# A change to a kernel

A Trainium2 kernel in raw Bass. Each change is traced through the code before it is run; then its result is given, and at the end why.

## The inputs

The reference program's inputs, by name, type and shape:

~~~text
L0_attn_hidden_states: float32 [4, 1024, 256]
L0_attn_ln_weight: float32 [256]
L0_attn_in_proj_w: float32 [1216, 256]
L0_attn_conv_w: float32 [640, 4]
L0_attn_conv_b: float32 [640]
L0_attn_dt_bias: float32 [64]
L0_attn_A_log: float32 [64]
L0_attn_D: float32 [64]
L0_attn_norm_weight: float32 [512]
L0_attn_out_proj_w: float32 [256, 512]
L0_ffn_gate_w: float32 [64, 256]
L0_ffn_experts_w1: float32 [64, 176, 256]
L0_ffn_experts_w2: float32 [64, 256, 176]
L0_ffn_shared_gate_up: float32 [704, 256]
L0_ffn_shared_down: float32 [256, 352]
~~~

## The kernel

This version passes the check below. Parts that the changes do not touch are left out, as marked.

~~~python
import numpy as np
import concourse.bass as bass
from concourse import mybir
from contextlib import ExitStack, contextmanager
F32 = mybir.dt.float32
ALU = mybir.AluOpType
ACT = mybir.ActivationFunctionType
B, T, H = 4, 1024, 256
CI, NS, NH, P = 512, 64, 64, 8
TAPS, CH = 4, 32
EPS = 1e-5
TILE = 128
NT = B * T // TILE
HALF = TILE // 2
# ... lines 15 to 18 left out
CT = TILE // CH
HQ = 4
HG = NH // HQ
GT = 4
NG = NT // GT
NE, EI, TOPK = 64, 176, 6
EK = EI // 2
SI = 2 * EI
SB = -(-SI // 128)
REGION = B * T
ROW = H + 3 * TOPK
PAGE = GT * TILE
PAGES = NE + B * T * TOPK // PAGE
FILL = PAGES * PAGE // (4 * NT)
# ... lines 33 to 36 left out
LEAD = 4
SLOTS = 8
def done(n, back=0):
    return n + 1 + LEAD - back
def wait_alone(eng, sem, value, passed):
    eng.wait_ge(sem, value)
    eng.sem_inc(passed, 1)
@contextmanager
def loop_semaphores(nc, names):
    with ExitStack() as ctx:
        sems = {name: ctx.enter_context(nc.semaphore(name)) for name in names.split()}
        with nc.Block() as block:
            @block.vector
            def _(dve):
                for s in sems.values():
                    dve.sem_inc(s, LEAD)
        yield sems
        with nc.Block() as block:
            @block.vector
# ... lines 56 to 64 stand in the diff
    NQ = NT // QT
    W = QT * NH
# ... lines 67 to 73 stand in the diff
        s = {name: once("p1_" + name) for name in names.split()}
        x_loaded = [once(f"p1_x_loaded{q}") for q in range(X)]
        xin = sb("p1_x", [128, X, GT, H])
        xl = sb("p1_xl", [128, 2, GT, H])
# ... lines 78 to 90 stand in the diff
        def group(a, g):
            return a[:, g * GT:(g + 1) * GT]
        @block.sync
        def _(sp):
            def load(g):
                if g >= X:
                    sp.wait_ge(s["normed"], g - X + 1)
                sp.dma_start(xin[:, g % X], group(x_tiles, g)).then_inc(x_loaded[g % X], 16)
            for g in range(X):
                load(g)
            for name in late:
                sp.dma_start(c[name][:], src[name]).then_inc(s["late_loaded"], 16)
            for g in range(X, NG):
# ... lines 104 to 111 stand in the diff
                q = g % 2
                dve.wait_ge(x_loaded[g % X], 16 * (g // X + 1))
                if g >= 2:
                    dve.wait_ge(s["normed"], g - 1)
                for t in range(GT):
                    last = nc.vector.bn_stats(st[:, q, t, :], xin[:, g % X, t, :])
# ... lines 118 to 126 left out
            def biases(g):
# ... lines 128 to 132 left out
                nc.vector.scalar_tensor_tensor(group(res["nbias"], g), mv[:, q, :, 0], -1.0, group(res["rstd"], g),
                                               ALU.mult, ALU.mult).then_inc(s["kept_stats"], 1)
            def add_bias(g):
                dve.wait_ge(s["dt_done"], g + 1)
                nc.vector.tensor_tensor(group(res["dt"], g), ps_dt[g % 2][:],
                                        c["dt_bias"][:, None, :].to_broadcast([128, GT, NH]),
# ... lines 139 to 142 left out
            def softplus(n):
# ... lines 144 to 153 left out
                nc.vector.scalar_tensor_tensor(res["dA"][:, n * QT:(n + 1) * QT, :], res["dt"][:, n * QT:(n + 1) * QT, :], -1.0,
                                               c["a_log"][:, None, :].to_broadcast([128, QT, NH]),
                                               ALU.mult, ALU.mult).then_inc(s["dA"], 1)
            def fold_dt(n):
                z = piece("dt", n)
                dve.wait_ge(s["exps0"], n + 1)
                nc.vector.scalar_tensor_tensor(piece("to_end", n), piece("to_end", n), 0.25, z, ALU.mult, ALU.mult)\
                    .then_inc(s["states_dt"], 1)
                dve.wait_ge(s["dA"], n + 1)
# ... lines 163 to 170 left out
                        last = nc.vector.tensor_scalar(c["w_dt"][:, k, :], c["w_dt"][:, k, :], c["ln_w"][:, k:k + 1], None,
                                                       ALU.mult)
# ... lines 173 to 191 left out
        def _(pool):
# ... lines 193 to 207 left out
            for g in range(NG):
                powers(g)
                if g == 2:
                    pool.wait_ge(s["late_loaded"], 16 * len(late))
# ... lines 212 to 215 left out
                if g >= 4:
                    b = g - 4
                    nc.gpsimd.tensor_scalar(c["w_out"][:, b, :], c["w_out"][:, b, :], c["norm_w"][:, b:b + 1], None, ALU.mult)
                    last = nc.gpsimd.tensor_scalar(kept["skip_diag"][:, b, :], c["ident"][:], c["skip"][:, b:b + 1], 0.5,
# ... lines 220 to 222 left out
        def _(act):
            def norm(g):
# ... lines 225 to 228 left out
                for t in range(GT):
                    last = nc.scalar.activation(xl[:, q, t, :], xin[:, g % X, t, :], ACT.Identity,
                                                bias=small[:, q, 3, t:t + 1], scale=small[:, q, 2, t:t + 1])
                last.then_inc(s["normed"], 1)
            def keep_xT(g):
                for k in range(KH):
                    act.wait_ge(s["turned"], KH * g + k + 1)
                    nc.scalar.activation(group(res["tokT"], g)[:, :, k, :],
                                         ps_turn[(KH * g + k) % 3][:].rearrange("p (a b) -> p a b", a=GT), ACT.Copy)                        .then_inc(s["kept_xT"], 1)
# ... lines 238 to 241 left out
                nc.scalar.activation(e[:, n], e[:, n], ACT.Exp, scale=-1.0).then_inc(s["small_exp"], 1)
            def log(n):
                act.wait_ge(s["one_more"], n + 1)
                nc.scalar.activation(lg[:, n], u[:, n], ACT.Ln).then_inc(s["log"], 1)
            def decay_exps(n):
# ... lines 247 to 257 stand in the diff
                if g < NG:
                    norm(g)
                if g == 0:
                    act.wait_ge(s["early_loaded"], 16 * len(early))
                    nc.scalar.activation(c["a_log"][:], c["a_log"][:], ACT.Exp).then_inc(s["a_exp"], 1)
                if 1 <= g < NG + 1:
# ... lines 264 to 275 left out
        def _(pe):
            def turn(g):
# ... lines 278 to 281 left out
                for k in range(KH):
# ... lines 283 to 285 left out
                    for t in range(GT):
                        last = nc.tensor.transpose(ps_turn[i % 3][:, t * TILE:(t + 1) * TILE],
                                                   xl[:, q, t, k * 128:(k + 1) * 128], c["ident"][:])
                    last.then_inc(s["turned"], 1)
            def dt(g):
# ... lines 291 to 294 left out
                for t in range(GT):
                    for k in range(KH):
                        last = nc.tensor.matmul(ps_dt[g % 2][:, t, :], res["tokT"][:, g * GT + t, k, :], c["w_dt"][:, k, :],
                                                start=(k == 0), stop=(k == KH - 1))
                last.then_inc(s["dt_done"], 1)
            def decay_sums(n):
                pe.wait_ge(s["dA"], n + 1)
                for k, name in enumerate(("later", "whole0", "whole1")):
                    i = 3 * n + k
# ... lines 304 to 317 stand in the diff
                if 1 <= g < NG + 1:
                    dt(g - 1)
                if g in (7, 8):
                    decay_sums(g - 7)
# ... lines 322 to 333 stand in the diff
            return ctx.enter_context(nc.sbuf_tensor(name, shape, F32))
        def bank(name):
            return ctx.enter_context(nc.psum_tensor(name, [128, 512], F32))
        xw = kept["xw"]
        acc = sb("acc", [128, NB, 2, HALF])
        th = sb("th", [128, NB, TILE])
        cv = sb("cv", [128, 2, NB, 2, HALF])
        gate = sb("gate", [128, 2, CI])
        gth = gate
        cx = kept["cx"]
# ... lines 344 to 355 stand in the diff
        ysq = et
        skip_diag = kept["skip_diag"]
        xin = sb("xin", [128, 2, H])
        xl = sb("xl", [128, 2, H])
        small = sb("small", [128, 2, 4])
        pa, pb, pc, pd, pg, ph = (bank(f"bank_{k}") for k in ("xbc", "bc", "out", "x", "diag", "off"))
        ring = [bank("ring0"), bank("ring1")]
        parts = (range(0, 2), range(2, NB))
        projected = [pa[:, 0:128], pa[:, 128:256], pb[:, 128:256], pb[:, 256:384], pb[:, 0:128]]
        cb = pb[:, 0:TILE].rearrange("p (b j l) -> p b j l", b=2, j=2)
        off = ph[:].rearrange("p (k b j l) -> p k b j l", k=XB, b=2, j=2)
# ... lines 367 to 380 stand in the diff
            def tokens(n):
                return [res["tokT"][:, bass.ds(n, 1), k, :].rearrange("p a b -> p (a b)") for k in range(KH)]
            def project_xbc(n, part):
                xt = tokens(n)
                pe.wait_ge(s[("gate", "cb_masked")[part]], done(n, 1))
                for b in parts[part]:
                    for k in range(KH):
                        last = nc.tensor.matmul(projected[b], c["w_xbc"][:, k, b * 128:(b + 1) * 128], xt[k],
                                                start=(k == 0), stop=(k == KH - 1))
                last.then_inc(s[("proj_x0", "proj_xbc")[part]], 1)
            def project_gate(n):
                xt = tokens(n)
                pe.wait_ge(s["tap0"], done(n))
                for b in range(XB):
                    for k in range(KH):
                        last = nc.tensor.matmul(pa[:, b * 128:(b + 1) * 128], c["w_gate"][:, k, b * 128:(b + 1) * 128],
                                                xt[k], start=(k == 0), stop=(k == KH - 1))
                last.then_inc(s["proj_gate"], 1)
            def turn(n, q):
                xbc = cv[:, q].rearrange("p a b c -> p a (b c)")
                pe.wait_ge(s["xbc"], done(n))
                nc.tensor.transpose(pb[:, 0:128], xbc[:, XB, :], c["ident"][:]).then_inc(s["turned_bc"], 1)
                pe.wait_ge(s["e_exp"], done(n, 1))
                for b in range(XB):
                    last = nc.tensor.transpose(pd[:, b * 128:(b + 1) * 128], xbc[:, b, :], c["ident"][:])
                last.then_inc(s["turned_x"], 1)
            def c_times_b(n, q):
                pe.wait_ge(s["moved_bc"], done(n))
                pe.wait_ge(s["b_kept"], done(n))
                for j in range(2):
# ... lines 411 to 431 stand in the diff
                pe.wait_ge(s["spread"], done(n))
                pe.wait_ge(s["y_both"], done(n, 1))
                if 0 in chunks:
                    for b in range(XB):
                        nc.tensor.matmul(pg[:, 128 * b:128 * b + 128], skip_diag[:, b, :], xbc[:, b, :],
                                         start=(b == 0), stop=False)
                for ch in chunks:
                    pe.wait_ge(s[f"m{ch}"], done(n))
                    for g in range(HG):
                        last = nc.tensor.matmul(pg[32 * (g % 4):32 * (g % 4) + 32,
                                                   128 * (g // 4) + CH * ch:128 * (g // 4) + CH * ch + CH],
                                                xbd[:, q, ch, g, :], m[:, q, ch, g, :], start=False,
                                                stop=(ch == CT - 1 and g >= HG - 4))
                if CT - 1 in chunks:
                    last.then_inc(s["y_diag"], 1)
            def states(n, q, j):
# ... lines 448 to 456 left out
                for b in range(2):
                    ch, rows = 2 * b + j, slice(CH * (2 * b + j), CH * (2 * b + j) + CH)
                    last = nc.tensor.matmul(ring[j][NS * b:NS * b + NS, :], bn[rows, q, :], xdec[rows, q, :],
                                            start=True, stop=True)
                last.then_inc(s[f"s{j}"], 1)
            def project_out(n, q):
                pe.wait_ge(s["y_gated"], done(n))
                pe.wait_ge(s["attn"], done(n, 1))
                for b in range(XB):
                    last = nc.tensor.matmul(pc[:, 0:H], y[:, q, b * 128:(b + 1) * 128], c["w_out"][:, b, :],
                                            start=(b == 0), stop=(b == XB - 1))
                pe.wait_ge(s["y_sq"], done(n))
                for b in range(XB):
# ... lines 470 to 483 stand in the diff
                within_chunks(n, q, (2, 3))
                if ahead > 0:
                    turn(n + 1, 1 - q)
                states(n, q, 0)
                if ahead > 0:
                    c_times_b(n + 1, 1 - q)
                if ahead > 1:
                    project_xbc(n + 2, 0)
                states(n, q, 1)
            project_xbc(0, 0)
            project_xbc(0, 1)
            project_gate(0)
# ... lines 496 to 507 stand in the diff
            def newest_tap(n, q):
                act.wait_ge(s["taps_halo"], done(n, 2))
                act.wait_ge(s["xbc"], done(n, 1))
                for blocks, ready, sem in zip(parts, ("proj_x0", "proj_xbc"), ("tap0", "tap1")):
                    act.wait_ge(s[ready], done(n))
                    for b in blocks:
                        src = projected[b].rearrange("p (a t) -> p a t", a=2)
                        nc.scalar.activation(xw[:, q, b, :, TAPS - 1:], src, ACT.Copy)
                        last = nc.scalar.activation(acc[:, b], src, ACT.Identity,
                                                    bias=c["conv_b"][:, b:b + 1], scale=c["conv_w"][:, b, TAPS - 1:TAPS])
# ... lines 518 to 526 left out
            def keep_b(n, q):
                act.wait_ge(s["turned_bc"], done(n))
                act.wait_ge(s["s1"], done(n, 2))
                nc.scalar.activation(bn[:, q], pb[:, 0:NS], ACT.Copy).then_inc(s["b_kept"], 1)
            def chunk_exps(n, chunks):
                for ch in chunks:
                    act.wait_ge(s[f"d{ch}"], done(n))
                    nc.scalar.activation(ring[ch % 2][:], ring[ch % 2][:], ACT.Exp).then_inc(s[f"e{ch}"], 1)
            def spread(n, q):
                act.wait_ge(s["x_dt"], done(n))
                act.wait_ge(s["y_diag"], done(n, 2))
                for ch in range(CT):
                    for h in range(HQ):
                        src = xdt[CH * ch:CH * ch + CH, q, :].rearrange("p (g h c) -> p g h c", h=HQ, c=P)[:, :, h, :]
                        last = nc.scalar.activation(xbd[CH * h:CH * h + CH, q, ch, :, P * h:P * h + P], src, ACT.Copy)
                last.then_inc(s["spread"], 1)
            def token_exps(n, q):
                act.wait_ge(s["e_sum"], done(n))
                act.wait_ge(s["out_done"], done(n, 2))
                nc.scalar.activation(et[:, q], pd[:], ACT.Exp).then_inc(s["e_exp"], 1)
            def layer_input(n, q, it):
                act.wait_ge(s[f"x_loaded{q}"], 16 * it + 16 + LEAD)
                act.wait_ge(s["attn"], done(n, 2))
                nc.scalar.activation(xl[:, q], xin[:, q], ACT.Identity, bias=res["nbias"][:, bass.ds(n, 1)],
                                     scale=res["rstd"][:, bass.ds(n, 1)]).then_inc(s["xl"], 1)
# ... lines 552 to 554 left out
            def tile_round(n, q, it, ahead=2):
                token_exps(n, q)
                chunk_exps(n, (2, 3))
                if ahead > 0:
                    conv_tanh(n + 1)
                    gate_tanh(n + 1, 1 - q)
                    keep_b(n + 1, 1 - q)
                    spread(n + 1, 1 - q)
                layer_input(n, q, it)
                if ahead > 1:
                    newest_tap(n + 2, q)
                if ahead > 0:
                    chunk_exps(n + 1, (0, 1))
                squares(n, q)
# ... lines 569 to 572 left out
            spread(0, 0)
            newest_tap(1, 1)
            chunk_exps(0, (0, 1))
            tile_round(0, 0, 0)
            with act.Fori(0, NT // 2 - 2) as it:
                tile_round(2 * it + 1, 1, it)
                tile_round(2 * it + 2, 0, it + 1)
            for n in range(NT - 3, NT):
# ... lines 581 to 610 stand in the diff
                sems = (("tap0", "tap0_older0", "tap0_older1", "conv0"), ("tap1", "tap1_older0", "tap1_older1", "conv"))[part]
                for k in range(TAPS - 1):
                    dve.wait_ge(s[sems[k]], done(n))
                    for b in parts[part]:
                        last = nc.vector.scalar_tensor_tensor(acc[:, b], xw[:, q, b, :, k:k + HALF],
                                                              c["conv_w"][:, b, k:k + 1], acc[:, b],
# ... lines 617 to 621 left out
                nc.vector.tensor_copy(xw[:, q, :, :, 0:TAPS - 1], xw[:, q, :, :, HALF:HALF + TAPS - 1])\
# ... lines 623 to 627 left out
            def silu_conv(n, q):
                dve.wait_ge(s["conv_tanh"], done(n))
                dve.wait_ge(s["y_diag"], done(n, 2))
# ... lines 631 to 634 left out
            def move_bc(n, q):
# ... lines 636 to 638 left out
                for b in range(2):
                    ct = xbc[NS:2 * NS, XB, HALF * b:HALF * b + HALF].rearrange("p (a b) -> p a b", a=2)
                    nc.vector.tensor_copy(cx[NS * b:NS * b + NS, q, :, b, :], ct)
                    bt = xbc[0:NS, XB, HALF * b:HALF * b + HALF].rearrange("p (a b) -> p a b", a=2)
                    last = nc.vector.tensor_copy(brep[NS * b:NS * b + NS, q],
                                                 bt[:, :, None, :].to_broadcast([NS, 2, HQ, CH]))
                last.then_inc(s["moved_bc"], 1)
            def scale_x(n, q):
                dve.wait_ge(s["turned_x"], done(n))
                dve.wait_ge(s["spread"], done(n, 2))
                px = pd[:].rearrange("p (h c) -> p h c", c=P)
                for out, by, sem in ((xdt, "dt", "x_dt"), (xdec, "to_end", "x_dec")):
                    if sem == "x_dec":
                        dve.wait_ge(s["s1"], done(n, 2))
                    f = res[by][:, bass.ds(n, 1), :].rearrange("p a b -> p (a b)")
                    nc.vector.tensor_tensor(out[:, q].rearrange("p (h c) -> p h c", c=P), px,
                                            f[:, :, None].to_broadcast([128, NH, P]), ALU.mult).then_inc(s[sem], 1)
            def mask_cb(n, q):
                dve.wait_ge(s["cb_done"], done(n))
                nc.vector.tensor_tensor(cbm[:, q], pb[:, 0:TILE].rearrange("p (a b) -> p a b", a=CT),
                                        c["until32q"][:, None, :].to_broadcast([128, CT, CH]), ALU.mult)\
                    .then_inc(s["cb_masked"], 1)
            def weigh(n, q, chunks):
                dve.wait_ge(s["cb_masked"], done(n))
                dve.wait_ge(s["y_diag"], done(n, 2))
                for ch in chunks:
                    dve.wait_ge(s[f"e{ch}"], done(n))
                    nc.vector.tensor_tensor(m[:, q, ch], ring[ch % 2][:].rearrange("p (a b) -> p a b", a=HG),
                                            cbm[:, q, ch][:, None, :].to_broadcast([128, HG, CH]), ALU.mult)\
                        .then_inc(s[f"m{ch}"], 1)
            def decay_state(n, q, j):
                st = state[:, q].rearrange("p (h c) -> p h c", c=P)
                f = res[f"decay{j}"][:, bass.ds(n, 1), :].rearrange("p a b -> p (a b)")
                dve.wait_ge(s[f"y_off{j}"], done(n))
                dve.wait_ge(s["state0" if j else "state1"], done(n) if j else done(n, 2))
                nc.vector.tensor_tensor(st, st, f[:, :, None].to_broadcast([128, NH, P]), ALU.mult)\
                    .then_inc(s[f"decayed{j}"], 1)
            def add_state(n, q, j):
                dve.wait_ge(s[f"decayed{j}"], done(n))
                dve.wait_ge(s[f"s{j}"], done(n))
                nc.vector.tensor_tensor(state[:, q], state[:, q], ring[j][:], ALU.add).then_inc(s[f"state{j}"], 1)
# ... lines 680 to 685 left out
            def gated_y(n, q):
                dve.wait_ge(s["y_scaled"], done(n))
                dve.wait_ge(s["y_diag"], done(n))
# ... lines 689 to 693 left out
            def mean_square(n, q):
                dve.wait_ge(s["out_done"], done(n))
                nc.vector.tensor_scalar(small[:, q, 0:1], pc[:, H:H + 1], 1.0 / CI, EPS, ALU.mult, ALU.add)\
                    .then_inc(s["ms_eps"], 1)
            def add_input(n, q):
                dve.wait_ge(s["rms"], done(n))
                dve.wait_ge(s["xl"], done(n))
# ... lines 701 to 703 left out
            def tile_round(n, q, ahead=True, behind=True):
                if ahead:
                    older_taps(n + 1, 1 - q, 0)
                weigh(n, q, (0, 1))
                if ahead:
                    older_taps(n + 1, 1 - q, 1)
                if behind:
                    mean_square(n - 1, 1 - q)
                weigh(n, q, (2, 3))
                if ahead:
                    silu_conv(n + 1, 1 - q)
                    move_bc(n + 1, 1 - q)
                if behind:
                    add_input(n - 1, 1 - q)
                if ahead:
                    scale_x(n + 1, 1 - q)
                    silu_gate(n + 1, 1 - q)
                decay_state(n, q, 0)
                add_state(n, q, 0)
                if ahead:
                    mask_cb(n + 1, 1 - q)
                decay_state(n, q, 1)
                scale_off(n, q)
                add_state(n, q, 1)
                gated_y(n, q)
# ... lines 729 to 742 left out
def route(nc, once, c, tok, x_tiles, x_rows):
# ... lines 744 to 749 left out
    with ExitStack() as ctx:
        def sb(name, shape, dt=F32):
            return ctx.enter_context(nc.sbuf_tensor(name, shape, dt))
        s = {name: once("p3_" + name) for name in names.split()}
        x_loaded = [once(f"p3_x_loaded{q}") for q in range(2)]
        xin = sb("p3_x", [128, 2, GT, H])
# ... lines 756 to 774 left out
        slot, row, scattered = tok["scatter_to"], tok["row"], tok["scattered"]
# ... lines 776 to 786 left out
        def _(sp):
            for n in range(NG):
                if n >= 2:
                    sp.wait_ge(s["x2"], n - 1)
                sp.dma_start(xin[:, n % 2], group(x_tiles, n)).then_inc(x_loaded[n % 2], 16)
        @block.vector
        def _(dve):
# ... lines 794 to 808 left out
            def add_attention(n):
                dve.wait_ge(s["a_norm"], n + 1)
                dve.wait_ge(x_loaded[n % 2], 16 * (n // 2 + 1))
                nc.vector.tensor_tensor(group(tok["x2"], n), an[:], xin[:, n % 2], ALU.add).then_inc(s["x2"], 1)
# ... lines 813 to 817 left out
            def hidden(n, b):
                rows, r, i = blocks[b][1], (n * SB + b) % 2, n * SB + b
# ... lines 820 to 1010 left out
        def _(act):
# ... lines 1012 to 1049 left out
            def gate_tanh(n, b):
                rows = blocks[b][1]
# ... lines 1052 to 1079 left out
        def _(pe):
# ... lines 1081 to 1098 left out
            def gate_up(n, b):
                i, rows = n * SB + b, blocks[b][1]
# ... lines 1101 to 1119 left out
                nc.tensor.matmul(cnt[:, 0:GT * NE], c["before"][:], sel[:, n % 2].rearrange("p a b -> p (a b)"),
                                 start=True, stop=False)
# ... lines 1122 to 1137 left out
def scatter_rows(nc, tok, n, tiles):
    r = n % 4
    for t in tiles:
        for k in range(TOPK):
            nc.gpsimd.indirect_dma_start(tok["x_rows"], bass.IndirectOffsetOnAxis(ap=tok["scatter_to"][:, r, t, k:k + 1], axis=0),
                                         tok["row"][:, r, t, :], None).then_inc(tok["scattered"][n], 16)
def tables(nc, once, c, tok, tab_ints, tab_floats):
    I32 = mybir.dt.int32
    J = MAXT // 128
    names = ("step counted ints_ready floats_ready ints_stored floats_stored ints_loaded floats_loaded")
    with ExitStack() as ctx:
        def sb(name, shape, dt=F32):
            return ctx.enter_context(nc.sbuf_tensor(name, shape, dt))
# ... lines 1151 to 1153 left out
        end = sb("p4_end", [128, NE])
        begin = sb("p4_begin", [128, NE])
# ... lines 1156 to 1159 left out
        ahead = sb("p4_ahead", [128, J, NE])
# ... lines 1161 to 1238 left out
        def _(sp):
            sp.wait_ge(s["floats_ready"], 1)
            sp.dma_start(tab_floats.rearrange("(p j) -> p j", p=128), floats[:]).then_inc(s["floats_stored"], 16)
            sp.wait_ge(s["floats_stored"], 16)
            sp.dma_start(tok["expert"][:, 0:MAXT], tab_floats[None, :].to_broadcast([128, MAXT])).then_inc(s["floats_loaded"], 16)
            sp.wait_ge(s["floats_loaded"], 16)
# ... lines 1245 to 1252 left out
def experts(nc, once, c, tok, dram, x_rows, y_rows):
# ... lines 1254 to 1259 left out
    with loop_semaphores(nc, names) as s, ExitStack() as ctx:
        def sb(name, shape, dt=F32):
            return ctx.enter_context(nc.sbuf_tensor(name, shape, dt))
        def banks(name):
            return [ctx.enter_context(nc.psum_tensor(f"p5_{name}{q}", [128, 512], F32)) for q in range(2)]
# ... lines 1265 to 1286 left out
        def _(sp):
            def load(e):
                freed = sp.value_load(tok["freed"][0:1, bass.ds(e, 1)], min_val=0, max_val=MAXT)
                sp.wait_ge(s["h"], freed + LEAD)
                sp.wait_ge(s["w_loaded"], 32 * e + LEAD)
                sp.dma_start(w1[:, bass.ds(e % WB, 1), :].rearrange("p a b -> p (a b)"),
                             dram["w1"][bass.ds(e, 1)].rearrange("a p b -> (a p) b")).then_inc(s["w_loaded"], 16)
                sp.wait_ge(s["y"], freed + LEAD)
                sp.dma_start(w2[:, bass.ds(e % WB, 1), :].rearrange("p a b -> p (a b)"),
                             dram["w2"][bass.ds(e, 1)].rearrange("a p b -> (a p) b")).then_inc(s["w_loaded"], 16)
# ... lines 1297 to 1300 left out
            sp.wait_ge(s["w_loaded"], 32 * NE + LEAD)
        @block.gpsimd
        def _(pool):
            def scatter(n, q):
                wait_alone(pool, s["targets"], done(n), s["pool_passed"])
                wait_alone(pool, s["y_kept"], done(n), s["pool_passed"])
# ... lines 1307 to 1316 left out
            for q in range(WIDE):
                wait_alone(pool, y_scattered[q], 16 * n_rounds + 16, s["pool_passed"])
        @block.tensor
        def _(pe):
            def turn(n, q, it):
                pe.wait_ge(s[f"x_loaded{q}"], 16 * it + 16 + LEAD)
# ... lines 1323 to 1326 left out
            def up(n, q):
                e, buffer_2 = expert_of(pe, n)
                buffer = e % WB
                pe.wait_ge(s["w_loaded"], 32 * e + 32 + LEAD)
# ... lines 1331 to 1365 left out
        def _(dve):
# ... lines 1367 to 1369 left out
            def keep_xT(n, q):
                dve.wait_ge(s["turned"], done(n))
                dve.wait_ge(s["h"], done(n, 2))
                nc.vector.tensor_copy(xT[:, q % 2], ps_x[q % 2][:, 0:KH * TILE]).then_inc(s["xT"], 1)
# ... lines 1374 to 1410 left out
        def _(act):
            def load_x(n, q):
                page = act.value_load(tok["page"][0:1, bass.ds(n, 1)], min_val=0, max_val=PAGES * PAGE // 128 - 1)
                act.dma_start(xe[:, q], pages[bass.ds(page, 1)].rearrange("a p r -> (a p) r")).then_inc(s[f"x_loaded{q}"], 16)
# ... lines 1415 to 1418 left out
            def keep_hT(n, q):
                act.wait_ge(s["h_turned"], done(n))
                act.wait_ge(s["y"], done(n, 2))
                nc.scalar.activation(hT[:, q % 2], ps_t[q % 2][0:EK, 0:2 * TILE], ACT.Copy).then_inc(s["hT"], 1)
# ... lines 1423 to 1431 left out
            with act.Fori(0, rounds(act)) as it:
                for q in range(WIDE):
# ... lines 1434 to 1440 left out
                    act.wait_ge(y_scattered[q], 16 * it + 16)
                    nc.scalar.activation(ys[:, q], ps_y[q % 2][:, 0:H], ACT.Identity, scale=weight[:, q]).then_inc(s["y_kept"], 1)
            n_rounds = rounds(act)
            for q in range(WIDE):
                wait_alone(act, s[f"x_loaded{q}"], 16 * n_rounds + 16 + (16 if q < 2 else 0) + LEAD, s["act_passed"])
def combine(nc, c, tok, y_rows, out):
# ... lines 1447 to 1449 left out
    with ExitStack() as ctx:
        def sb(name, shape, dt=F32):
            return ctx.enter_context(nc.sbuf_tensor(name, shape, dt))
        s = {name: ctx.enter_context(nc.semaphore("p6_" + name)) for name in names.split()}
        loaded = [ctx.enter_context(nc.semaphore(f"p6_loaded{q}")) for q in range(WIDE)]
        stored = [ctx.enter_context(nc.semaphore(f"p6_stored{q}")) for q in range(2)]
        yg = sb("p6_y", [128, WIDE, TOPK, H])
        acc = sb("p6_acc", [128, 2, GT, H])
        res = sb("p6_res", [128, 2, GT, H])
# ... lines 1459 to 1464 left out
        def _(sp):
            for n in range(NT):
                if n >= WIDE:
                    sp.wait_ge(s["summed"], n - WIDE + 1)
                sp.dma_start(yg[:, n % WIDE], y_of[n][:, 0:TOPK, :]).then_inc(loaded[n % WIDE], 16)
# ... lines 1470 to 1476 left out
                nc.tensor.matmul(total[g % 4][:, t], c["ident"][:], tok["shared"][:, n, :], start=True, stop=False)
                for k in range(TOPK):
                    last = nc.tensor.matmul(total[g % 4][:, t], c["ident"][:], yg[:, n % WIDE, k, :], start=False,
                                            stop=(k == TOPK - 1))
# ... lines 1481 to 1488 left out
        def _(dve):
# ... lines 1490 to 1504 left out
            def result(g):
# ... lines 1506 to 1508 left out
                nc.vector.tensor_tensor(res[:, g % 2], acc[:, g % 2], tok["x2"][:, GT * g:GT * g + GT, :], ALU.add)\
                    .then_inc(s["result"], 1)
            for g in range(NG):
# ... lines 1512 to 1515 left out
            nbias(NG - 1)
            result(NG - 1)
        @block.scalar
        def _(act):
            for g in range(NG):
# ... lines 1521 to 1526 left out
                last.then_inc(s["norm"], 1)
                act.wait_ge(s["result"], g + 1)
                act.dma_start(out[:, GT * g:GT * g + GT, :], res[:, g % 2]).then_inc(stored[g % 2], 16)
            for q in range(2):
                act.wait_ge(stored[q], 16 * (NG // 2))
# ... lines 1532 to 1537 stand in the diff
        def sb(name, shape, dt=F32):
# ... lines 1539 to 1559 stand in the diff
               "xm": attn, "x2": sb("x2", [128, NT, H]), "shared": sb("shared", [128, NT, H]),
               "run": sb("run", [128, NE]), "tile": sb("tile", [1, MAXT + 8], mybir.dt.int32),
               "page": sb("page", [1, MAXT + 8], mybir.dt.int32), "expert": sb("expert", [128, MAXT + 8]),
               "page_key": sb("page_key", [128, NG + 1, NE]), "page_id": sb("page_id", [128, NG + 1, NE]),
               "freed": sb("freed", [1, NE], mybir.dt.int32), "rounds": sb("rounds", [1, 1], mybir.dt.int32)}
        with ExitStack() as inner:
            tok["row"] = inner.enter_context(nc.sbuf_tensor("row", [128, 4, GT, ROW], F32))
            route(nc, once, c, tok, dram["x"], x_rows)
            tables(nc, once, c, tok, tab_ints, tab_floats)
        experts(nc, once, c, tok, dram, x_rows, y_rows)
        combine(nc, c, tok, y_rows, out)
def constants():
    p, l = np.arange(128)[:, None], np.arange(128)[None, :]
    same = (p // CH) == (l // CH)
    f = np.float32
# ... lines 1575 to 1581 stand in the diff
    k["before"] = p < l
    k["all"] = np.ones((128, 128))
    k["expert"] = np.broadcast_to(np.arange(NE), (128, NE))
    k["region"] = np.broadcast_to(np.arange(NE) * PAGE, (128, NE))
    k["key"] = np.broadcast_to(np.arange(NE) * (REGION // PAGE) + 1, (128, NE))
    token = np.arange(B * T).reshape(NT, 128).T
    k["token"] = (token[:, :, None] * SLOTS + np.arange(TOPK) + 1).reshape(128, NT, TOPK)
    k["blank"] = (B * T + p) * SLOTS + np.arange(4) + 1
    k["tile"] = np.arange(MAXT).reshape(128, -1)
    return {n: np.ascontiguousarray(a, dtype=f) for n, a in k.items()}
def kernel(L0_attn_hidden_states, L0_attn_ln_weight, L0_attn_in_proj_w, L0_attn_conv_w, L0_attn_conv_b, L0_attn_dt_bias,
# ... lines 1593 to 1596 left out
    def columns(a):
        return np.asarray(a).reshape(-1, 128).T
    def rows(a):
        a = np.asarray(a)
        return a.reshape(-1, 128, a.shape[1]).transpose(1, 0, 2)
    def everywhere(a):
        return np.broadcast_to(np.asarray(a), (128, len(a)))
    x = np.asarray(L0_attn_hidden_states)
    tiles = x.reshape(PAIRS, 2, NT // PAIRS, HALF, H).transpose(1, 3, 2, 0, 4).reshape(128, NT, H)
    w_in = np.asarray(L0_attn_in_proj_w)
    arrays = constants()
    arrays["w_gate"] = rows(w_in[:CI].T)
    arrays["w_xbc"] = rows(w_in[CI:CI + NB * 128].T)
# ... lines 1610 to 1631 left out
    src = {n: nc.dram_tensor("in_" + n, a.shape, F32, kind="ExternalInput").ap() for n, a in arrays.items()}
    dram = {n: nc.dram_tensor("in_" + n, a.shape, F32, kind="ExternalInput").ap() for n, a in big.items()}
# ... lines 1634 to 1638 left out
~~~

## The check

Each version is built for the chip and then run in the instruction-level simulator with its race detector on. The run must end, and the outputs must be finite and agree with the reference within bounds. A version can fail by a data race, a semaphore race, a deadlock, NaN or inf, wrong values, a read of memory that it has not written, or a refusal by the build. The simulator fills memory that was never written with NaN and refuses most reads of bytes that still belong to an earlier tile. The race detector takes semaphore waits and drains, with what follows from them, as order. Queue order serves between TensorE's matmuls and transposes, except in the row-tile case below; on another engine it does not order a compute instruction's write after an earlier compute instruction's read, whatever the distance. It also counts as data races, when nothing orders them, two engines on one PSUM bank and 32-partition quadrant, reads included; two matmuls from different row tiles of one tiling mode into one bank and quadrant; and two Pool instructions in which different Q7 cores both read or both write the same 16 partitions, the cores being counted from each operand's start partition. A wait on an engine's compute instruction covers its earlier compute instructions. Most reads of SBUF or PSUM bytes last written under another tensor's name are refused, padding included.

## Change 1, to the kernel above

~~~diff
--- before.py
+++ after.py
@@ -56,9 +56,9 @@
             def _(dve):
                 for s in sems.values():
                     dve.sem_clear(s)
-def prepare(nc, once, c, src, res, kept, x_tiles):
+def prepare(nc, once, c, src, res, kept, x_tiles, cum_rows):
     early = ("ident", "minus_half", "ln_w", "w_dt", "dt_bias", "a_log", "later", "whole0", "whole1")
-    late = ("w_xbc", "w_gate", "conv_b", "conv_w", "until32", "until32q", "until", "ones", "w_out", "norm_w", "skip")
+    late = ("w_xbc", "w_gate", "conv_b", "conv_w", "until32q", "until", "spread", "ones", "w_out", "norm_w", "skip")
     later = [name for name in src if name not in early + late]
     X = 3
     QT = 8
@@ -67,7 +67,7 @@
     names = ("early_loaded late_loaded later_loaded w_dt_scaled a_exp weights_scaled "
              "stats mean_var var scale eps_var rstd nbias kept_stats normed turned kept_xT dt_done dt_kept "
              "absolute small_exp one_more log correction correction2 softplus dA sums0 sums1 sums2 exps0 exps1 exps2 states_dt halved "
-             "permuted permuted_kept")
+             "summed_rows sums_kept sums_stored0 sums_stored1")
     with ExitStack() as ctx:
         def sb(name, shape):
             return ctx.enter_context(nc.sbuf_tensor(name, shape, F32))
@@ -78,13 +78,14 @@
         st = sb("p1_st", [128, 2, GT, 6])
         mv = sb("p1_mv", [128, 2, GT, 2])
         small = sb("p1_small", [128, 2, 4, GT])
+        cum = sb("p1_cum", [NH, 2, GT * TILE])
         e = sb("p2_e", [128, NQ, W])
         u = sb("p2_u", [128, NQ, W])
         lg = sb("p2_l", [128, NQ, W])
         ps_turn = [ctx.enter_context(nc.psum_tensor(f"p1_turn{q}", [128, GT * TILE], F32)) for q in range(3)]
         ps_dt = [ctx.enter_context(nc.psum_tensor(f"p1_dt{q}", [128, GT, NH], F32)) for q in range(2)]
         ps = [ctx.enter_context(nc.psum_tensor(f"p2_sum{k}", [128, W], F32)) for k in range(2)]
-        ps_perm = ctx.enter_context(nc.psum_tensor("p2_perm", [128, CT, QT * HG], F32))
+        ps_rows = ctx.enter_context(nc.psum_tensor("p2_rows", [NH, GT, TILE], F32))
         block = ctx.enter_context(nc.Block())
         def piece(name, n):
             return res[name][:, n * QT:(n + 1) * QT, :].rearrange("p a b -> p (a b)")
@@ -104,8 +105,14 @@
                 load(g)
             for name in later:
                 sp.dma_start(c[name][:], src[name]).then_inc(s["later_loaded"], 16)
+            for g in range(NG):
+                sp.wait_ge(s["sums_kept"], g + 1)
+                sp.dma_start(cum_rows[:, g * GT * TILE:(g + 1) * GT * TILE],
+                             cum[:, g % 2]).then_inc(s[f"sums_stored{g % 2}"], 16)
             sp.wait_ge(s["late_loaded"], 16 * len(late))
             sp.wait_ge(s["later_loaded"], 16 * len(later))
+            for q in range(2):
+                sp.wait_ge(s[f"sums_stored{q}"], 16 * (NG // 2))
         @block.vector
         def _(dve):
             def moments(g):
@@ -247,11 +254,11 @@
                 for k, name in enumerate(("to_end", "decay0", "decay1")):
                     act.wait_ge(s[f"sums{k}"], n + 1)
                     nc.scalar.activation(piece(name, n), ps[(3 * n + k) % 2][:], ACT.Exp).then_inc(s[f"exps{k}"], 1)
-                act.wait_ge(s["permuted"], n + 1)
-                for ch in range(CT):
-                    last = nc.scalar.activation(res["dAp"][:, ch, n * QT:(n + 1) * QT, :],
-                                                ps_perm[:, ch].rearrange("p (a b) -> p a b", a=QT), ACT.Copy)
-                last.then_inc(s["permuted_kept"], 1)
+                for g in (2 * n, 2 * n + 1):
+                    act.wait_ge(s["summed_rows"], g + 1)
+                    if g >= 2:
+                        act.wait_ge(s[f"sums_stored{g % 2}"], 16 * (g // 2))
+                    nc.scalar.activation(cum[:, g % 2], ps_rows[:].rearrange("h a b -> h (a b)"), ACT.Copy).then_inc(s["sums_kept"], 1)
             for name in early:
                 act.dma_start(c[name][:], src[name]).then_inc(s["early_loaded"], 16)
             for g in range(NG + 5):
@@ -304,14 +311,13 @@
                     if i >= 2:
                         pe.wait_ge(s[f"exps{(i - 2) % 3}"], (i - 2) // 3 + 1)
                     nc.tensor.matmul(ps[i % 2][:], c[name][:], piece("dA", n), start=True, stop=True).then_inc(s[f"sums{k}"], 1)
-                if n:
-                    pe.wait_ge(s["permuted_kept"], n)
-                for ch in range(CT):
-                    for h in range(HQ):
-                        dA = res["dA"][:, n * QT:(n + 1) * QT, :].rearrange("p a (g h) -> p a g h", h=HQ)[:, :, :, h]
-                        last = nc.tensor.matmul(ps_perm[CH * h:CH * h + CH, ch, :], c["ident"][:, CH * ch:CH * ch + CH], dA,
-                                                start=True, stop=True)
-                last.then_inc(s["permuted"], 1)
+                pe.wait_ge(s["late_loaded"], 16 * len(late))
+                for g in (2 * n, 2 * n + 1):
+                    if g:
+                        pe.wait_ge(s["sums_kept"], g)
+                    for t in range(GT):
+                        last = nc.tensor.matmul(ps_rows[:, t], res["dA"][:, g * GT + t, :], c["until"][:], start=True, stop=True)
+                    last.then_inc(s["summed_rows"], 1)
             for g in range(NG + 4):
                 if g < NG:
                     turn(g)
@@ -322,12 +328,15 @@
                 if g == 11:
                     decay_sums(2)
                     decay_sums(3)
-def scan(nc, c, res, kept, x_tiles, x_rows):
+def scan(nc, c, res, kept, x_tiles, x_rows, cum_rows):
     names = ("proj_x0 proj_xbc proj_gate tap0 tap0_older0 tap0_older1 conv0 tap1 tap1_older0 tap1_older1 conv taps_halo conv_tanh xbc gate_tanh gate turned_x turned_bc moved_bc b_kept "
-             "cb_done cb_masked masked_dA stage_dA "
+             "cb_done cb_masked cum_loaded0 cum_loaded1 "
              "d0 d1 d2 d3 e0 e1 e2 e3 m0 m1 m2 m3 x_dt x_dec spread y_diag e_sum e_exp y_off0 y_off1 "
              "s0 s1 decayed0 state0 decayed1 state1 "
              "y_scaled y_both y_gated y_sq out_done ms_eps rms xl attn x_loaded0 x_loaded1 filled pool_passed")
+    cum_t = cum_rows.rearrange("h (n t) -> n h t", t=TILE)
+    cum_l = cum_rows.rearrange("(g h) (n c l) -> n c h g l", h=HQ, c=CT, l=CH)
+    cum_s = cum_rows.rearrange("(g h) (n c l) -> n c g h l", h=HQ, c=CT, l=CH)
     blank_rows = x_rows.rearrange("(a p b) r -> a p (b r)", p=112, b=FILL // 112)
     with loop_semaphores(nc, names) as s, ExitStack() as ctx:
         def sb(name, shape):
@@ -344,12 +353,12 @@
         brep = sb("brep", [128, 2, 2, HQ, CH])
         bn = sb("bn", [128, 2, NS])
         cbm = sb("cbm", [128, 2, CT, CH])
-        v = sb("v", [128, 2, CT, HG, CH])
-        m = v
-        dst = sb("dst", [128, 2, CI])
+        m = sb("m", [128, 2, CT, HG, CH])
         xdt = sb("xdt", [128, 2, CI])
         xdec = sb("xdec", [128, 2, CI])
         xbd = kept["xbd"]
+        by_end, by_begin = kept["by_end"], kept["by_begin"]
+        cum = sb("cum", [NH, 2, TILE])
         et = sb("et", [128, 2, CI])
         state = kept["state"]
         y = sb("y", [128, 2, CI])
@@ -367,14 +376,31 @@
         block = ctx.enter_context(nc.Block())
         @block.sync
         def _(sp):
-            with sp.Fori(0, NT // 2) as it:
+            def load_sums(n, q):
+                sp.dma_start(cum[:, q], cum_t[bass.ds(n, 1)].rearrange("a h t -> (a h) t")).then_inc(s[f"cum_loaded{q}"], 16)
+                for ch in range(CT):
+                    row = HALF * (ch % 2)
+                    sp.dma_start(by_end[row:row + HQ, q, ch // 2].rearrange("h (g l) -> h g l", g=HG),
+                                 cum_l[bass.ds(n, 1), ch].rearrange("a h g l -> (a h) g l")).then_inc(s[f"cum_loaded{q}"], 16)
+                    sp.dma_start(by_begin[row + HQ:row + HQ + HG, q, ch // 2].rearrange("g (h l) -> g h l", h=HQ),
+                                 cum_s[bass.ds(n, 1), ch].rearrange("a g h l -> (a g) h l")).then_inc(s[f"cum_loaded{q}"], 16)
+            def tile_round(n, q, ahead=True):
+                sp.wait_ge(s["xl"], done(n, 2))
+                sp.dma_start(xin[:, q], x_tiles[:, bass.ds(n, 1), :].rearrange("p a b -> p (a b)")).then_inc(s[f"x_loaded{q}"], 16)
+                for j in range(4):
+                    sp.dma_start(blank_rows[bass.ds(4 * n + j, 1)].rearrange("a p r -> (a p) r"),
+                                 kept["fill"][0:112].rearrange("p a b -> p (a b)")).then_inc(s["filled"], 16)
+                if ahead:
+                    sp.wait_ge(s["d3"], done(n))
+                    sp.wait_ge(s["e_sum"], done(n))
+                    load_sums(n + 2, q)
+            load_sums(0, 0)
+            load_sums(1, 1)
+            with sp.Fori(0, NT // 2 - 1) as it:
                 for q in range(2):
-                    n = 2 * it + q
-                    sp.wait_ge(s["xl"], done(n, 2))
-                    sp.dma_start(xin[:, q], x_tiles[:, bass.ds(n, 1), :].rearrange("p a b -> p (a b)")).then_inc(s[f"x_loaded{q}"], 16)
-                    for j in range(4):
-                        sp.dma_start(blank_rows[bass.ds(4 * n + j, 1)].rearrange("a p r -> (a p) r"),
-                                     kept["fill"][0:112].rearrange("p a b -> p (a b)")).then_inc(s["filled"], 16)
+                    tile_round(2 * it + q, q)
+            tile_round(NT - 2, 0, ahead=False)
+            tile_round(NT - 1, 1, ahead=False)
             sp.wait_ge(s["filled"], 16 * 4 * NT + LEAD)
         @block.tensor
         def _(pe):
@@ -411,21 +437,22 @@
                     last = nc.tensor.matmul(cb[:, :, j, :], brep[:, q, j].rearrange("p a b -> p (a b)"),
                                             cx[:, q, j].rearrange("p a b -> p (a b)"), start=True, stop=True)
                 last.then_inc(s["cb_done"], 1)
-            def decay_sums(n, q, chunks):
-                pe.wait_ge(s["masked_dA"], done(n))
+            def decay_sums(n, q, chunks, use):
+                pe.wait_ge(s[f"cum_loaded{q}"], 16 * (2 * CT + 1) * use + 16 * (2 * CT + 1) + LEAD)
                 for ch in chunks:
                     if ch >= 2:
                         pe.wait_ge(s[f"m{ch - 2}"], done(n))
                     else:
                         pe.wait_ge(s[f"state{ch}"], done(n, 1))
-                    nc.tensor.matmul(ring[ch % 2][:], c["later"][:], v[:, q, ch].rearrange("p a b -> p (a b)"),
+                for ch in chunks:
+                    rows = slice(HALF * (ch % 2), HALF * (ch % 2) + HQ + HG + CH)
+                    nc.tensor.matmul(ring[ch % 2][:], by_begin[rows, q, ch // 2], by_end[rows, q, ch // 2],
                                      start=True, stop=True).then_inc(s[f"d{ch}"], 1)
             def token_sums(n, q):
-                pe.wait_ge(s["stage_dA"], done(n))
                 pe.wait_ge(s["x_dec"], done(n))
                 for b in range(XB):
-                    last = nc.tensor.matmul(pd[:, b * 128:(b + 1) * 128], dst[:, q, b * 128:(b + 1) * 128],
-                                            c["until"][:], start=True, stop=True)
+                    last = nc.tensor.matmul(pd[:, b * 128:(b + 1) * 128], c["spread"][0:NH, b * 128:(b + 1) * 128],
+                                            cum[:, q], start=True, stop=True)
                 last.then_inc(s["e_sum"], 1)
             def within_chunks(n, q, chunks):
                 xbc = cv[:, q].rearrange("p a b c -> p a (b c)")
@@ -470,14 +497,14 @@
                     last = nc.tensor.matmul(pc[:, H:H + 1], ysq[:, q, b * 128:(b + 1) * 128], c["ones"][:, 0:1],
                                             start=(b == 0), stop=(b == XB - 1))
                 last.then_inc(s["out_done"], 1)
-            def tile_round(n, q, ahead=2, behind=True):
+            def tile_round(n, q, use, ahead=2, behind=True):
                 if ahead > 0:
                     project_xbc(n + 1, 1)
-                decay_sums(n, q, (0, 1))
+                decay_sums(n, q, (0, 1), use)
                 if behind:
                     project_out(n - 1, 1 - q)
                 token_sums(n, q)
-                decay_sums(n, q, (2, 3))
+                decay_sums(n, q, (2, 3), use)
                 within_chunks(n, q, (0, 1))
                 if ahead > 0:
                     project_gate(n + 1)
@@ -496,12 +523,12 @@
             turn(0, 0)
             c_times_b(0, 0)
             project_xbc(1, 0)
-            tile_round(0, 0, behind=False)
+            tile_round(0, 0, 0, behind=False)
             with pe.Fori(0, NT // 2 - 2) as it:
-                tile_round(2 * it + 1, 1)
-                tile_round(2 * it + 2, 0)
+                tile_round(2 * it + 1, 1, it)
+                tile_round(2 * it + 2, 0, it + 1)
             for n in range(NT - 3, NT):
-                tile_round(n, n % 2, ahead=min(2, NT - 1 - n))
+                tile_round(n, n % 2, n // 2, ahead=min(2, NT - 1 - n))
             project_out(NT - 1, 1)
         @block.scalar
         def _(act):
@@ -581,30 +608,13 @@
                 tile_round(n, n % 2, n // 2, ahead=min(2, NT - 1 - n))
         @block.gpsimd
         def _(pool):
-            def stage(n, q):
-                wait_alone(pool, s["e_sum"], done(n, 2), s["pool_passed"])
-                dA = res["dA"][:, bass.ds(n, 1), :].rearrange("p a b -> p (a b)")
-                nc.gpsimd.tensor_copy(dst[:, q].rearrange("p (a b) -> p a b", b=P),
-                                      dA[:, :, None].to_broadcast([128, NH, P])).then_inc(s["stage_dA"], 1)
-                pool.wait_ge(s["y_diag"], done(n, 2))
-                for ch in range(CT):
-                    dA = res["dAp"][:, ch, bass.ds(n, 1), :].rearrange("p a b -> p (a b)")
-                    last = nc.gpsimd.tensor_tensor(v[:, q, ch], dA[:, :, None].to_broadcast([128, HG, CH]),
-                                                   c["until32"][:, None, :].to_broadcast([128, HG, CH]), ALU.mult)
-                last.then_inc(s["masked_dA"], 1)
             def rms(n, q):
                 pool.wait_ge(s["ms_eps"], done(n))
                 nc.gpsimd.tensor_tensor(small[:, q, 1:2], small[:, q, 0:1], c["minus_half"][:, 0:1], ALU.pow)\
                     .then_inc(s["rms"], 1)
-            stage(0, 0)
-            stage(1, 1)
-            with pool.Fori(0, NT // 2 - 1) as it:
+            with pool.Fori(0, NT // 2) as it:
                 for q in range(2):
-                    n = 2 * it + q
-                    rms(n, q)
-                    stage(n + 2, q)
-            rms(NT - 2, 0)
-            rms(NT - 1, 1)
+                    rms(2 * it + q, q)
         @block.vector
         def _(dve):
             def older_taps(n, q, part):
@@ -1532,6 +1542,7 @@
 def build(nc, src, dram, out):
     x_rows = nc.dram_tensor("x_rows", (PAGES * PAGE, ROW), F32, kind="Internal").ap()
     y_rows = nc.dram_tensor("y_rows", ((B * T + 128) * SLOTS, H), F32, kind="Internal").ap()
+    cum_rows = nc.dram_tensor("cum_rows", (NH, NT * TILE), F32, kind="Internal").ap()
     tab_ints = nc.dram_tensor("tile_ints", (2, MAXT), mybir.dt.int32, kind="Internal").ap()
     tab_floats = nc.dram_tensor("tile_floats", (MAXT,), F32, kind="Internal").ap()
     with ExitStack() as ctx:
@@ -1539,21 +1550,25 @@
             return ctx.enter_context(nc.sbuf_tensor(name, shape, dt))
         def once(name):
             return ctx.enter_context(nc.semaphore(name))
-        c = {name: sb("c_" + name, list(ap.shape)) for name, ap in src.items()}
+        scan_only = ("w_xbc", "w_gate", "w_dt", "conv_w", "conv_b", "until", "until32q", "later", "whole0", "whole1",
+                     "spread", "by_end", "by_begin")
+        c = {name: sb("c_" + name, list(ap.shape)) for name, ap in src.items() if name not in scan_only}
         tokT = sb("tokT", [128, NT, KH, TILE])
         attn = tokT[:].rearrange("p n k t -> p n (k t)")
         zero = sb("zero", [128, H])
         with ExitStack() as inner:
+            for name in scan_only:
+                c[name] = inner.enter_context(nc.sbuf_tensor("c_" + name, list(src[name].shape), F32))
             res, kept = {"tokT": tokT, "attn": attn}, {"zero": zero}
             for name, shape in (("rstd", [128, NT]), ("nbias", [128, NT]), ("dt", [128, NT, NH]), ("dA", [128, NT, NH]),
-                                ("to_end", [128, NT, NH]), ("decay0", [128, NT, NH]), ("decay1", [128, NT, NH]),
-                                ("dAp", [128, CT, NT, HG])):
+                                ("to_end", [128, NT, NH]), ("decay0", [128, NT, NH]), ("decay1", [128, NT, NH])):
                 res[name] = inner.enter_context(nc.sbuf_tensor("r_" + name, shape, F32))
             for name, shape in (("fill", [128, FILL // 112, ROW]), ("xw", [128, 2, NB, 2, TAPS - 1 + HALF]), ("cx", [128, 2, 2, 2, CH]),
                                 ("xbd", [128, 2, CT, HG, HQ * P]), ("state", [128, 2, CI]), ("skip_diag", [128, XB, 128])):
                 kept[name] = inner.enter_context(nc.sbuf_tensor(name, shape, F32))
-            prepare(nc, once, c, src, res, kept, dram["x"])
-            scan(nc, c, res, kept, dram["x"], x_rows)
+            kept["by_end"], kept["by_begin"] = c["by_end"], c["by_begin"]
+            prepare(nc, once, c, src, res, kept, dram["x"], cum_rows)
+            scan(nc, c, res, kept, dram["x"], x_rows, cum_rows)
         tok = {"x_rows": x_rows, "scatter_to": sb("scatter_to", [128, 4, GT, TOPK], mybir.dt.uint32),
                "scattered": [once(f"scattered{n}") for n in range(NG)],
                "zero": zero,
@@ -1575,7 +1590,14 @@
     k = {"ident": np.eye(128), "ones": np.ones((128, 4)), "minus_half": np.full((128, 8), -0.5)}
     k["later"] = same & (p > l)
     k["until"] = same & (p <= l)
-    k["until32"] = (p % CH) <= l[:, :CH]
+    row, col = (np.arange(128) % HALF)[:, None], np.arange(CH)
+    by_head, by_group = row == np.arange(HQ), row - HQ == np.arange(HG)
+    from_here, ahead = row - HQ - HG == col, (row >= HQ + HG) & (col < row - HQ - HG)
+    begin = np.repeat(by_head, CH, axis=1) + np.tile(from_here, (1, HQ))
+    end = -1.0 * np.repeat(by_group, CH, axis=1) - 2.0 ** 24 * np.tile(ahead, (1, HG))
+    k["by_begin"] = np.broadcast_to(begin[:, None, None, :], (128, 2, 2, HQ * CH))
+    k["by_end"] = np.broadcast_to(end[:, None, None, :], (128, 2, 2, HG * CH))
+    k["spread"] = (np.arange(CI)[None, :] // P) == p
     k["until32q"] = 0.25 * ((p % CH) <= l[:, :CH])
     for j in range(2):
         k[f"whole{j}"] = (p // CH) == 2 * (l // NS) + j
~~~

### Trace

1. The hunks in order:
 - `prepare` takes `cum_rows`; `late` loses `until32` and gains `spread`.
 - Semaphores `permuted*` give way to `summed_rows sums_kept sums_stored0/1`.
 - New `p1_cum` [64,2,512]; PSUM `ps_rows` [64,4,128] replaces `ps_perm`.
 - SP stores `cum` to DRAM; ACT copies `ps_rows` to `cum`; PE forms prefix sums with `until`.
 - `scan`: `cum_loaded0/1` replace `masked_dA stage_dA`; `v` and `dst` go, `m` is its own tensor, `cum` [64,2,128] is new, `by_end`/`by_begin` are taken over.
 - SP gets `load_sums`; PE `decay_sums` and `token_sums` get new operands and a `use` argument; Pool keeps only `rms`.
 - `build`: DRAM `cum_rows`, a `scan_only` allocation, no `dAp`. `constants`: three new arrays, no `until32`.

2. Sizes: NT=32, NG=8, NQ=4, W=512. `ps_rows` is 4*128*4 = 2048 B, one bank. Banks in `prepare` are 3+2+2+1 = 8. Each matmul has lhsT `dA` tile [128,64], rhs `until` [128,128] and output [64,128], all legal. Tiles g*4+t for g=2n,2n+1 are 8n..8n+7, exactly what `pe.wait_ge(s["dA"], n + 1)` covers. `until` is in `late`, and `pe.wait_ge(s["late_loaded"], 16 * len(late))` is the full count.

3. Can ACT and PE meet in `ps_rows`? g=0: PE writes, `summed_rows`=1, ACT copies, `sums_kept`=1. g=1: PE waits `sums_kept`>=1 before writing. The last, g=7, waits 7. ACT's read waits `summed_rows` g+1. The bank alternates under waits in both directions.

4. Does `cum[:, g % 2]` get overwritten under its store? g=2 waits `sums_stored0`>=16, g=3 `sums_stored1`>=16, g=7 `sums_stored1`>=48, which are the stores of g=0, 1 and 1,3,5. SP issues store g only after `sums_kept` g+1, so at most one store per semaphore is in flight. At the end SP waits 64 on each, so all 8*512 = 4096 columns of the 64 rows have landed before the block closes.

5. Could the new waits deadlock `prepare`? In `decay_sums(0)` PE already needs `exps0` from ACT's `decay_exps(0)` for i=2. The wait for `sums_kept` 1 needs ACT to finish the exps (sums0..2 all issued earlier) and copy g=0. In `decay_sums(1)` i=5 needs exps0>=2, so ACT is already inside `decay_exps(1)`; its g=2 copy needs PE's `summed_rows` 3, issued before PE waits for that copy, and SP's store 0, which follows loads that wait on `normed` up to 5. ACT's call placement is in left-out lines, but PE already required ACT to be inside the same call. No cycle is added.

6. The DMA operands. `cum_t[ds(n,1)]` is [1,64,128], merged over a size-1 dimension, to `cum[:, q]` [64,128]. `cum_l` gives [4,16,32] into `by_end[row:row+4]`; `cum_s` gives [16,4,32] into `by_begin[row+4:row+20]`, with row 0 or 64. Only dim 0 steps partitions. Merging a size-1 dim whose stride does not fit also occurs in `tokens`, where a has stride 256 beside b's count of 128; that form builds.

7. Count of `cum_loaded`: 1+2*4 = 9 DMAs, 144 per load. PE waits `144*use + 144 + LEAD`. Tile 0: 148; tile 1 (it=0): 148; tile 2 (use 1): 292; tile 31 (use 15): 2308. SP's loads: 0, 1, then n+2 for n=0..29, so 2..31, 16 per parity, total 2304+4. The Trainium skill warns that two DMAs in flight on one semaphore make an intermediate count meaningless. Here the wait is for the sum of everything issued, and the next load on that q follows `d3` of the tile that waited. The count cannot be met by another load.

8. Does `load_sums(n+2, q)` overwrite operands still being read? Readers are the four decay matmuls and `token_sums`. SP waits `d3` done(n) and `e_sum` done(n) before the nine DMAs; `d3` is PE's last reader. Closed.

9. SP now holds back xin of n+1 until `d3(n)`. `d3(n)` needs `m1(n)`, hence ACT's `chunk_exps(n,(0,1))`, issued in ACT round n-1 after `layer_input(n-1)`. Its xin was issued in SP round n-1, after `d3(n-2)`. The chain runs backwards in n only. Tile 0 opens with `xl` done(0,2)=3 against LEAD=4. No hang.

10. Grouped waits in `decay_sums`. `d0` now also waits `state1(n-1)`; formerly `d1` waited it with no PE work between that DVE needs. DVE reaches `add_state(n-1,1)` through `cb_done(n)`, `y_off1(n-1)` and `s1(n-1)`, all earlier on PE; `scale_off` is partly left out, but it already preceded the `state1` that `d1` awaited. For (2,3), m1 depends on d1, already issued. No cycle.

11. Row tiles: ch 0,2 use partitions 0..51 into `ring[0]`, ch 1,3 use 64..115 into `ring[1]`. Rows 4+16+32 = 52 fit a 64-row tile at 0 or 64; M=128, N=512, one bank. Can the two tiles share a bank? No: parity selects both tile and ring. Within one ring, ch 2 follows m0 and ch 0 follows `state0`, which follows DVE's read of the states. ACT's exp and DVE's read of a ring precede m0/m1, which gate the next write.

12. `pd`: `token_sums` uses K=64 at partition 0, waits `x_dec` (both DVE reads of `pd`), and `turn(n+1)` waits `e_exp`. Its `cum` operand was covered by the same queue's earlier `cum_loaded` wait in `decay_sums(n,(0,1))`.

13. Values. Old result: the sum of dA over s'<s<=l. New: begin rows 0-3 select h and give cum[4g+h,l]; rows 4-19 give -cum[4g+h,s']; rows 20-51 give -2^24 when l<s'. So cum[l]-cum[s'] for l>=s', zero on the diagonal; otherwise a huge negative whose exp is 0, where `until32q` masks anyway. There is no large positive exponent. `spread[h,c]` is c//8==h, so `token_sums` gives cum[head,t], as before. `until` restricts sums to a chunk, which is what both uses need.

14. Who writes constant rows? `by_end` and `by_begin` fall into `later` in `prepare`, loaded on `later_loaded`, whose full count SP awaits. `load_sums` replaces only by_end rows 0-3 and by_begin rows 4-19 of each half, under the same tensor names. Shapes [128,2,2,512] and [128,2,2,128] match indices q and ch//2.

15. Removed Pool block: `stage` carried waits on `e_sum(n-2)` and `y_diag(n-2)`. Is any order lost? `m` now needs `y_diag` done(n,2), which `weigh` waits itself. `cbm` reuse: `cb_done(n)` follows PE's `within_chunks(n-2)` wait on m3, so DVE's write follows its reads. `rms` writes `small[:, q, 1:2]` after `ms_eps(n)`, which follows `add_input(n-2)` on DVE. `minus_half` is read by the same cores on the same partitions.

16. Freed constants: `scan_only` tensors vanish before `route`. Later printed uses are `before` and `ident`; left-out lines might use others, but nothing printed does. Likewise `until32` has no printed reader left.

17. Space at the scan: -8192 (`dAp`) -4096 (`dst`) -128 (`until32`) +8192 +2048 (`by_*`) +2048 (`spread`) +1024 (`cum`) = +896 B. `prepare` grows 8064 B, yet its own buffers (about 49 KiB) stay under those of `scan` (over 56 KiB). Later phases shrink. The limit total cannot be formed from the printed lines, and this growth is small.

18. No fault is found. The riskiest new access is the DMA rewrite of `by_end`/`by_begin`/`cum` for tile n+2, closed by `sp.wait_ge(s["d3"], done(n))` with the PE wait on 144 per load. The remaining doubt lies in left-out uses of freed constants and in total space. The forecast is a pass.

Verdict before the run: it passes the check (chance of passing: 84 in 100).

### Result

The version passed the check. It also gave the right result on a Trainium2 chip.

## Why change 1 passed

A near version produced NaN or inf:

~~~text
NonfiniteError: dt.float32@ring0_set:[[512, 128], [1, 512]]_acted has 21570 nonfinite elements, 32.9132080078125%
~~~

From that version to this one (the hunks that bear on the fault; 2 others are left out):

~~~diff
--- before.py
+++ after.py
@@ -445,6 +446,6 @@
                         pe.wait_ge(s[f"state{ch}"], done(n, 1))
                 for ch in chunks:
-                    rows = slice(CH * ch, CH * ch + HQ + HG)
-                    nc.tensor.matmul(ring[ch % 2][:], by_begin[rows, q, :], by_end[rows, q, :],
+                    rows = slice(HALF * (ch % 2), HALF * (ch % 2) + HQ + HG + CH)
+                    nc.tensor.matmul(ring[ch % 2][:], by_begin[rows, q, ch // 2], by_end[rows, q, ch // 2],
                                      start=True, stop=True).then_inc(s[f"d{ch}"], 1)
             def token_sums(n, q):
@@ -673,6 +674,6 @@
                 for ch in chunks:
                     dve.wait_ge(s[f"e{ch}"], done(n))
-                    nc.vector.scalar_tensor_tensor(m[:, q, ch], ring[ch % 2][:].rearrange("p (a b) -> p a b", a=HG), 1.0,
-                                                   cbm[:, q, ch][:, None, :].to_broadcast([128, HG, CH]), ALU.min, ALU.mult)\
+                    nc.vector.tensor_tensor(m[:, q, ch], ring[ch % 2][:].rearrange("p (a b) -> p a b", a=HG),
+                                            cbm[:, q, ch][:, None, :].to_broadcast([128, HG, CH]), ALU.mult)\
                         .then_inc(s[f"m{ch}"], 1)
             def decay_state(n, q, j):
@@ -1586,8 +1591,11 @@
     k["later"] = same & (p > l)
     k["until"] = same & (p <= l)
-    row = np.arange(128) % CH
-    by_head, by_group = (row[:, None] == np.arange(HQ)), (row[:, None] - HQ == np.arange(HG))
-    k["by_begin"] = np.broadcast_to(np.repeat(by_head, CH, axis=1)[:, None, :], (128, 2, HQ * CH))
-    k["by_end"] = np.broadcast_to(-1.0 * np.repeat(by_group, CH, axis=1)[:, None, :], (128, 2, HG * CH))
+    row, col = (np.arange(128) % HALF)[:, None], np.arange(CH)
+    by_head, by_group = row == np.arange(HQ), row - HQ == np.arange(HG)
+    from_here, ahead = row - HQ - HG == col, (row >= HQ + HG) & (col < row - HQ - HG)
+    begin = np.repeat(by_head, CH, axis=1) + np.tile(from_here, (1, HQ))
+    end = -1.0 * np.repeat(by_group, CH, axis=1) - 2.0 ** 24 * np.tile(ahead, (1, HG))
+    k["by_begin"] = np.broadcast_to(begin[:, None, None, :], (128, 2, 2, HQ * CH))
+    k["by_end"] = np.broadcast_to(end[:, None, None, :], (128, 2, 2, HG * CH))
     k["spread"] = (np.arange(CI)[None, :] // P) == p
     k["until32q"] = 0.25 * ((p % CH) <= l[:, :CH])
~~~

The place most easily broken is the `Exp` in `chunk_exps`, which covers the whole ring, masked pairs included. `dA` is softplus times `-1.0` times an exponential, so prefix sums fall along a chunk. For `l` before `s'` the product `cum[l] - cum[s']` is therefore positive and can be large.

This version keeps it negative: `rows` takes `HQ + HG + CH` = 52 partitions, and the last 32 add `- 2.0 ** 24 * np.tile(ahead, (1, HG))` through `from_here`. On the diagonal and for `l` after `s'`, `col < row - HQ - HG` is false and nothing is added.

The near version multiplied only `HQ + HG` = 4 + 16 = 20 rows, with no such term, and clipped with `ALU.min` against 1.0 only in `weigh`, after the exponential. The message names `ring0` with suffix `_acted`, so the ScalarE output is likely what was refused. Masked entries number 496 of 1024 per block, 31744 of 65536; the 21570 nonfinite ones fit inside that.

The rule comes from the check and the message: no inf on the way, even where `until32q` is zero. The near version on a chip: not run.

The trace in hindsight. The forecast was right. Step 13 decided it: it followed both operands and concluded "There is no large positive exponent", which is exactly what separates this version from the near one. Step 18 nevertheless named the DMA rewrite as the riskiest access; steps 7 and 8 close that properly (9 DMAs, 144 per load, 2308 for the last tile).

Step 17 is false in "those of `scan` (over 56 KiB)": the printed `scan` buffers add to 55,840 B, 54.5 KiB. Those of `prepare` come to 49,536 B, so its comparison still holds. Step 1 also gives `token_sums` a `use` argument; only `decay_sums` and PE's `tile_round` take one, and `token_sums(n, q)` keeps its signature.

Steps 5, 10 and 16 leaned partly on left-out lines; the pass settles the placement of `decay_exps`, `scale_off` and unseen uses of the freed constants, and also the open space total, for the check.

To carry over. When a masked sum before an exponential is replaced by a difference of prefix sums, work out the sign of the difference at the masked positions too: a clip or zero mask after the exponential comes too late for a check that refuses inf on the way.
